# A change to a kernel

A Trainium2 kernel in raw Bass. Each change is traced through the code before it is run; then its result is given, and at the end why.

## The inputs

From the reference program:

~~~python
kernel_name = 'mk_macaron_d2_jaxref_r8_925d19'
~~~

The reference program's inputs, by name, type and shape:

~~~text
L0_attn_X: float32 [2, 1024, 128]
L0_attn_W_KQV: float32 [384, 128]
L0_attn_W_O: float32 [128, 128]
L0_ffn_weight_q: int8 [128, 128]
L0_ffn_weight_scale: float32 [128]
L0_ffn_bias: float32 [128]
L1_attn_w_q: float32 [16, 64, 128]
L1_attn_w_k: float32 [16, 64, 128]
L1_attn_w_v: float32 [16, 64, 128]
L1_attn_w_o: float32 [1024, 128]
L1_ffn_w_gate: int32 [384, 128]
L1_ffn_w_up: int32 [384, 128]
L1_ffn_w_down: int32 [128, 384]
~~~

## The kernel

This version passes the check below. Parts that the changes do not touch are left out, as marked.

~~~python
from contextlib import ExitStack
from concourse import mybir
ALU = mybir.AluOpType
ACT = mybir.ActivationFunctionType
AX = mybir.AxisListType
F32 = mybir.dt.float32
BF16 = mybir.dt.bfloat16
F16 = mybir.dt.float16
I32 = mybir.dt.int32
I64 = mybir.dt.int64
U16 = mybir.dt.uint16
P = 128
B = 2
S = 1024
T = S // P
H = 16
D0 = P // H
D1 = 64
HID = 384
HC = HID // P
GH = 4
G = B * H // GH
GB = H // GH
NP = H // 2
PAIRS = B * NP
HR = P // GH
SLOTS = 4
Q_HIGH, Q_LOW = (0, 1), 2
K_HIGH, K_LOW = (0, 2), 1
SHIFT_SLOT = 3
SHIFT_ROW = SHIFT_SLOT * D0
SHIFT_TOP = 2.0**14
QK_BOUND = 4096.0
LN_EPS = 1e-5
Q_EPS = 1e-6
MAGIC = 1.5 * 2.0**23
RSQRT_FIRST = float(0x5F3759DF)
SCALE0 = float(D0) ** -0.5
SCALE1 = float(D1) ** -0.5
W_SCALE = 1.0 / 127.0
RING = 3
SETS = 3
def blocks(t, first, n=1):
    return (t, first * P, (first + n) * P)
E_CHUNKS = [
# ... lines 46 to 55 left out
M_CHUNKS = [
# ... lines 57 to 66 left out
DIAGONAL = (0, 8)
CH = len(E_CHUNKS)
BASE = 2
ADDS = CH - BASE
def placed(chunks):
    return [[(t, a, z, sum(y - x for _, x, y in pieces[:n])) for n, (t, a, z) in enumerate(pieces)]
            for pieces in chunks]
E_PLACED, M_PLACED = placed(E_CHUNKS), placed(M_CHUNKS)
LAST_IN = [max((c, q) for c, pieces in enumerate(E_CHUNKS) for q, (t, a, z) in enumerate(pieces) if a // 512 == bank)
           for bank in range(2)]
def maxima_of(rows, chunk):
    tiles = [t for t, _, _ in M_CHUNKS[chunk]]
    if len(tiles) == 1:
        return rows[:, :, tiles[0], 4:8]
    if len(tiles) == 2:
        return rows[:, :, tiles[0]:T:4, 2:4]
    return rows[:, :, tiles[0]:tiles[-1] + 1:tiles[1] - tiles[0], int(chunk not in DIAGONAL)]
def block_view(ap, chunk):
    n = len(M_CHUNKS[chunk])
    return ap.rearrange("p h (n k c) -> p h n k c", n=n, c=P) if n == 2 else ap.rearrange("p h (k c) -> p h k c", c=P)
def summed_columns(total, chunk):
    pieces = E_CHUNKS[chunk]
    if len(pieces) == 1 or chunk in DIAGONAL:
        return total[:, :, pieces[0][1]:pieces[-1][2]]
    _, a, z = pieces[0]
    every = pieces[1][1] - a
    view = total.rearrange("p h (n c) -> p h n c", c=every)
    return view[:, :, :, a % every:a % every + z - a]
GROUP_BUFS = 6
GROUP_LEAD = 8
KQ_AT, HEADS_AT, KEPT_AT, TURN_AT = 2, 6, 1, 13
CHUNK_BUFS = 6
SUM_AT, WO_AT, REC_AT, NORM_AT, SAVE_AT = 2, 4, 6, 1, 1
LEAD = 4
RUN = 2
PROJECT_AT = (0, 1, 4)
TURN_LAG = 1
WO_EARLY = NP - 2
WO_PARTS = 4
def group_plan():
    maxes = [("gmax", g, (i, u), "V") for g in range(G) for i in range(CH) for u in range(2)]
    steps = [("gkq", 0, None, "AV")]
    for k in range(2 * CH + GROUP_LEAD):
        steps.append(maxes.pop(0))
        if k == 1:
            steps.append(("gkq", 1, None, "AV"))
        if k == 2 * CH + 2:
            steps.append(("gturn", 0, None, "A"))
    for g in range(G):
        for k in range(2 * CH):
            steps.append(("gexp", g, divmod(k, 2), "A"))
            if maxes:
                steps.append(maxes.pop(0))
            if k == KQ_AT and g + 2 < G:
                steps.append(("gkq", g + 2, None, "AV"))
            if k == HEADS_AT and g:
                steps.append(("gheads", g - 1, None, "V"))
            if k == TURN_AT and g + 1 < G:
                steps.append(("gturn", g + 1, None, "A"))
    steps.append(("gheads", G - 1, None, "V"))
    return steps
def pair_plan():
    def project(p):
        return [("pq", p, None, "AV"), ("pk", p, None, "AV"), ("pv", p, None, "A")]
    def output(b, first, last, k):
        return ("wo", b, (first, last, k), "V")
    maxes = [("max", p, i, "V") for p in range(PAIRS) for i in range(CH)]
    steps = project(0)
    later = project(1)
    for i in range(CH + LEAD):
        steps.append(maxes.pop(0))
        if i % 2 == 0 and later:
            steps.append(later.pop(0))
        if i == CH - 1 + TURN_LAG:
            steps.append(("turn", 0, None, "A"))
    for p in range(PAIRS):
        ahead = project(p + 2) if p + 2 < PAIRS else []
        for i in range(CH):
            steps.append(("exp", p, i, "A"))
            if ahead and i in PROJECT_AT:
                steps.append(ahead[PROJECT_AT.index(i)])
            if maxes:
                steps.append(maxes.pop(0))
            if i == CH - 1 - LEAD + TURN_LAG and p + 1 < PAIRS:
                steps.append(("turn", p + 1, None, "A"))
            if i == SUM_AT and p:
                steps.append(("sum", p - 1, None, "A"))
            if WO_AT <= i < WO_AT + WO_PARTS and p == NP + 1:
                steps.append(output(0, 0, NP, i - WO_AT))
            if WO_AT <= i < WO_AT + WO_PARTS and p == PAIRS - 1:
                steps.append(output(1, 0, WO_EARLY, i - WO_AT))
    steps.append(("sum", PAIRS - 1, None, "A"))
    steps += [output(1, WO_EARLY, NP, k) for k in range(WO_PARTS)]
    return steps
def norm_steps(s, b):
    return [("ln", (s, b), k, "") for k in range(5)]
def int_ffn_steps(s, b):
    norm = norm_steps(s, b)
    return norm[:3] + [("bias", (s, b), None, "")] + norm[3:] + [("xq", (s, b), None, "A"), ("imm", (s, b), None, "V")]
def turned_norm_steps(s, b):
    return norm_steps(s, b) + [("xt", (s, b), None, "A")]
def gated_steps(s, b):
    return (turned_norm_steps(s, b) + [("up", (s, b), (c, half), "AV") for c in range(HC) for half in range(2)]
            + [("down", (s, b), None, "V")])
def first_steps(b):
    rope = [[("rope", (b, half), k, "") for k in range(4)] for half in range(2)]
    return (int_ffn_steps(0, b) + turned_norm_steps(1, b) + [("qk", b, 0, "V")] + rope[0][:2] + [("v", b, None, "A")]
            + rope[0][2:] + [("qk", b, 1, "V")] + rope[1])
def middle_steps(b):
    return ([("acts", b, None, "A"), ("wo0", b, None, "V")] + int_ffn_steps(2, b) + gated_steps(3, b)
            + turned_norm_steps(4, b))
def woven(base, extra, after, gap):
    left = list(extra)
    first = [step[:3] for step in base].index(after)
    steps = []
    for n, step in enumerate(base):
        steps.append(step)
        if n >= first and (n - first) % gap == 0 and left:
            steps.append(left.pop(0))
    assert not left
    return steps
def whole_plan():
    groups = group_plan()
    groups = woven(groups, first_steps(1) + [("convert", None, None, ""), ("wmax", 1, None, ""), ("scale", 1, None, "V")],
                   ("gexp", 0, (0, 0)), 2)
    groups = woven(groups, middle_steps(0), ("gheads", GB - 1, None), 4)
    pairs = pair_plan()
    pairs = woven(pairs, middle_steps(1), ("pv", 0, None), 4)
    pairs = woven(pairs, gated_steps(5, 0), ("wo", 0, (0, NP, WO_PARTS - 1)), 6)
    return [("wmax", 0, None, ""), ("scale", 0, None, "V")] + first_steps(0) + groups + pairs + gated_steps(5, 1)
PLAN = whole_plan()
AT = {step[:3]: n for n, step in enumerate(PLAN)}
SLOT_NO = [sum(bool(step[3]) for step in PLAN[:n]) for n in range(len(PLAN))]
USER_OF = [n for n, step in enumerate(PLAN) if step[3]]
READS = {e: [sum(e in step[3] for step in PLAN[:n + 1]) for n in range(len(PLAN))] for e in "AV"}
NORM_NO = {step[1]: n for n, step in enumerate([step for step in PLAN if step[0] == "ln" and step[2] == 0])}
BIAS_NO = {step[1]: n for n, step in enumerate([step for step in PLAN if step[0] == "bias"])}
FAST = ((0, 0), (1, 0), (5, 1))
def filled(*key):
    return SLOT_NO[AT[key]] + 1
def read(e, *key):
    return READS[e][AT[key]]
def last_before(n, *kinds):
    found = [m for m in range(n) if PLAN[m][0] in kinds]
    return found[-1] if found else None
def macaron_block_kernel(nc, x, w_kqv, w_o0, w_int, w_scale, bias, w_q, w_k, w_v, w_o1, w_gate, w_up,
                         w_down, ident, rope_cos, rope_sin, cut_q, cut_k, pick, shift_rows, scratch, out):
    ctx = ExitStack()
    with ctx:
        def sb(name, shape, dt=F32):
            return ctx.enter_context(nc.sbuf_tensor(name, shape, dt))
        def sem(name):
            return ctx.enter_context(nc.semaphore(name))
        X = sb("X", [P, B, T, P])
        D = sb("D", [P, T, P])
        XTF = sb("XTF", [P, S])
# ... lines 223 to 225 left out
        W = ffn_h[:, HC - 1].rearrange("p (t c) -> p t c", t=T)
        XQ = ffn_g[:, 0].bitcast(BF16).rearrange("p (t c) -> p t c", t=T)
        XQT = ffn_g[:, 1].bitcast(BF16)
# ... lines 229 to 235 left out
        stats = sb("stats", [P, 12, T])
        wmax = [sb(f"wmax_{k}", [P, 2]) for k in range(2)]
# ... lines 238 to 271 left out
        KT, QT = ([big[:, 8192 + 1024 * r + 512 * w:8192 + 1024 * r + 512 * (w + 1)].bitcast(F16) for r in range(SETS)]
# ... lines 273 to 278 left out
        rs0 = spare[:, 768:800].rearrange("p (t h) -> p t h", t=T)
        group_buf = [by_head(buf[r]) for r in range(GROUP_BUFS)]
        OT = buf[7]
        R = [V1s[:, half].rearrange("p (t c) -> p t c", t=4) for half in range(2)]
        R2 = [big[:, 11264 + 1024 * half:11264 + 1024 * (half + 1)].rearrange("p (t c) -> p t c", t=4) for half in range(2)]
        parts = [big[:, 8192 + 2048 * r:8192 + 2048 * (r + 1)].bitcast(F16).rearrange("p (m s) -> p m s", m=4)
                 for r in range(SETS)]
        QH, QL, KH, KL = ([parts[r][:, m] for r in range(SETS)] for m in range(4))
        SQ = [big[:, 14336 + 512 * r:14336 + 512 * (r + 1)].bitcast(F16) for r in range(2)]
        sums_s = [big[:, 15360 + 512 * r:15360 + 512 * (r + 1)] for r in range(2)]
        YT = big[:, 0:8192].rearrange("p (n s) -> p n s", n=NP)
        chunk_buf = [by_head(buf[r]) for r in range(CHUNK_BUFS)]
        Psum = [by_head(V0[:, :, :, :, :].rearrange("p b t h d -> p (b t h d)")[:, 0:2 * S]), by_head(psum_1[:]),
# ... lines 292 to 297 left out
        ps = ctx.enter_context(nc.psum_tensor("ps", [P, 8, 512], F32))
        def banks(b, n):
            return ps[:, b:b + n, :].rearrange("p a c -> p (a c)")
        def slot_of(n):
            return banks(2 * (SLOT_NO[n] % RING), 2)
        def by_tile(ap):
            return ap.rearrange("p (t c) -> p t c", t=T)
        x_in = [sem(f"x_in_{b}") for b in range(B)]
        kqv_in, rope_in, w_in, k_in, c_in, wo1_in = (sem("kqv_in"), sem("rope_in"), sem("w_in"), sem("k_in"),
                                                        sem("c_in"), sem("wo1_in"))
        slots_set, wprep, converted, acc_zeroed = sem("slots_set"), sem("wprep"), sem("converted"), sem("acc_zeroed")
        slot_filled, slot_act, slot_dve = sem("slot_filled"), sem("slot_act"), sem("slot_dve")
        slot_seen = {"A": slot_act, "V": slot_dve}
        ln_mean, ln_centred, ln_squared, ln_scaled, ln_out = (sem("ln_mean"), sem("ln_centred"), sem("ln_squared"),
                                                              sem("ln_scaled"), sem("ln_out"))
        bias_added = sem("bias_added")
        wmax_ready, scale_ready, w_scaled = sem("wmax_ready"), sem("scale_ready"), sem("w_scaled")
        rope_sum, high_done, low_done, dups_done = sem("rope_sum"), sem("high_done"), sem("low_done"), sem("dups_done")
        mx0_ready, shift0_set = sem("mx0_ready"), sem("shift0_set")
        pv0, acc0_saved = sem("pv0"), sem("acc0_saved")
        pv1, acc1_saved, summed = sem("pv1"), sem("acc1_saved"), sem("summed")
        mx_ready, shift_set = sem("mx_ready"), sem("shift_set")
# ... lines 320 to 326 left out
        K_LOADS, W_LOADS, C_LOADS = 4, 7, 4
        tile = lambda t: slice(t * P, (t + 1) * P)
        def small(ap):
            return ap.unsqueeze(2).to_broadcast([P, T, P])
# ... lines 331 to 347 left out
            def reciprocals(p):
                r = p % 2
                sp.wait_ge(rec_done, p + 1)
                sp.dma_start(scratch[r], cs[:, r]).then_inc(rec_out, 16)
                sp.wait_ge(rec_out, 16 * (p + 1))
                if p:
                    sp.wait_ge(normed, p)
                for h in range(2):
                    row = scratch[r, T * h:T * (h + 1)].rearrange("t c -> (t c)").unsqueeze(0)
                    sp.dma_start(rec_b[D1 * h:D1 * (h + 1), :], row.to_broadcast([D1, S])).then_inc(rec_in, 16)
# ... lines 358 to 378 left out
        def _(pool):
# ... lines 380 to 385 left out
            g.memset(mall, 3e38)
            pool.wait_ge(slots_set, 2)
            g.memset(Ks[:, :, :, :, SHIFT_SLOT, 0:2].rearrange("p b t h d -> p (b t h) d"), SHIFT_TOP).then_inc(slots_set, 1)
            pool.wait_ge(k_in, 16 * K_LOADS)
            g.tensor_copy(idb_s[:], id_s[:])
            g.tensor_copy(wint_s[:], raw_int.bitcast(I32).rearrange("p (c two) -> p c two", two=2)[:, :, 0])
            g.tensor_copy(idh_s[:], id_s[:])
            g.tensor_scalar(bias_s[:], bias_s[:], 0.5, None, ALU.mult)
            g.tensor_scalar(wsc_s[:], wsc_s[:], 0.5, None, ALU.mult).then_inc(wprep, 1)
            pool.wait_ge(wprep, 1)
            steps = [0]
            def link(ins):
                steps[0] += 1
                ins.then_inc(pool_step, 1)
                pool.wait_ge(pool_step, steps[0])
            def norm_pair(p):
                pool.wait_ge(acc1_saved, p + 1)
                pool.wait_ge(rec_in, 32 * (p + 1))
                if p == 0:
                    pool.wait_ge(slot_filled, filled("gkq", G - 1, None))
                if p >= NP:
                    pool.wait_ge(slot_filled, filled("wo", 0, (0, NP, WO_PARTS - 1)))
                g.tensor_tensor(YT[:, p % NP], y_raw[p % 2], rec_b[:], ALU.mult).then_inc(normed, 1)
            for n, (kind, key, arg, _) in enumerate(PLAN):
                if kind == "ln" and key not in FAST:
                    s, b = key
                    no = NORM_NO[key]
                    if arg == 1:
                        pool.wait_ge(ln_mean, no + 1)
                        before = last_before(n, "xt")
                        if before is not None:
                            pool.wait_ge(slot_filled, SLOT_NO[before] + 1)
                        pool.wait_ge(ln_out, no)
                        g.tensor_tensor(D[:], X[:, b], small(stats[:, 1]), ALU.add).then_inc(ln_centred, 1)
                    if arg == 4:
                        pool.wait_ge(ln_scaled, no + 1)
                        if s in (0, 2):
                            link(g.tensor_tensor(W, D[:], small(stats[:, 8]), ALU.mult))
                            link(g.tensor_scalar(W, W, MAGIC, MAGIC, ALU.add, ALU.subtract))
                            before = last_before(n, "xq")
                            if before is not None:
                                pool.wait_ge(slot_filled, SLOT_NO[before] + 1)
                            before = last_before(n, "up")
                            if before is not None:
                                pool.wait_ge(slot_dve, READS["V"][before])
                            g.tensor_scalar(XQ, W, 127.0, -128.0, ALU.min, ALU.max).then_inc(ln_out, 1)
                        else:
                            g.tensor_tensor(D[:], D[:], small(stats[:, 4]), ALU.mult).then_inc(ln_out, 1)
                if kind == "bias":
                    pool.wait_ge(ln_centred, NORM_NO[key] + 1)
                    g.tensor_tensor(X[:, key[1]], X[:, key[1]], bias_s[:].unsqueeze(1).to_broadcast([P, T, P]),
                                    ALU.add).then_inc(bias_added, 1)
                if kind == "rope" and (1, key[0]) not in FAST:
                    b, half = key
                    if arg == 0:
                        pool.wait_ge(slot_dve, read("V", "qk", b, half))
                        g.tensor_tensor(R[half], R[half], R2[half], ALU.add).then_inc(rope_sum, 1)
                    if arg == 2:
                        pool.wait_ge(high_done, 2 * b + half + 1)
                        for w, (at, first, low) in enumerate(((Ks, K_HIGH[0], K_LOW), (Qs, Q_HIGH[0], Q_LOW))):
                            at = at[:, b, 4 * half:4 * half + 4]
# ... lines 447 to 449 left out
                if kind == "convert":
                    pool.wait_ge(w_in, 16 * W_LOADS)
                    g.tensor_scalar(wg_s[:], raw_gu, W_SCALE, None, ALU.mult)
                    g.tensor_scalar(wd_s[:], raw_d, W_SCALE, None, ALU.mult).then_inc(converted, 1)
                if kind == "exp":
# ... lines 455 to 459 left out
                    g_no = (CH - BASE) * p + arg - BASE
                    pool.wait_ge(slot_act, READS["A"][n])
                    pool.wait_ge(pv1, CH * p + BASE)
                    before = ADDS * p + arg - BASE
                    if before:
                        pool.wait_ge(summed, before)
                    dst, src = summed_columns(total, arg), chunk_buf[g_no % CHUNK_BUFS]
                    if len(dst.shape) == 4:
                        src = src.rearrange("p h (n c) -> p h n c", n=dst.shape[2])
                    g.tensor_tensor(dst, dst, src, ALU.add).then_inc(summed, 1)
                if kind == "sum" and key == PAIRS - 1:
                    for p in range(PAIRS - 2, PAIRS):
                        norm_pair(p)
        @block.scalar
        def _(act):
# ... lines 475 to 477 left out
            def copy_out(n, dst, src):
                act.wait_ge(slot_filled, SLOT_NO[n] + 1)
                a.activation(dst, src, ACT.Copy).then_inc(slot_act, 1)
            def save_heads(g):
                act.wait_ge(pv0, CH * (g + 1))
                if g:
                    act.wait_ge(slot_filled, filled("gheads", g - 1, None))
                a.activation(OT, banks(6, 2), ACT.Copy).then_inc(acc0_saved, 1)
            def save_y(p):
                act.wait_ge(pv1, CH * (p + 1))
                if p >= 2:
                    act.wait_ge(normed, p - 1)
                a.activation(y_raw[p % 2], banks(6, 2), ACT.Copy).then_inc(acc1_saved, 1)
            for n, (kind, key, arg, readers) in enumerate(PLAN):
# ... lines 492 to 567 left out
                if kind == "exp":
# ... lines 569 to 575 left out
                    else:
                        dst = chunk_buf[g_no % CHUNK_BUFS]
                        if g_no >= CHUNK_BUFS:
                            old_p, old_c = divmod(g_no - CHUNK_BUFS, CH - BASE)
                            act.wait_ge(pv1, CH * old_p + old_c + BASE + 1)
                            act.wait_ge(summed, ADDS * old_p + old_c + 1)
                    act.wait_ge(slot_filled, SLOT_NO[n] + 1)
                    a.activation(dst, by_head(slot), ACT.Exp, scale=exp_scale[1][:, 0:1]).then_inc(slot_act, 1)
                if kind == "sum":
                    if key >= 2:
# ... lines 586 to 590 left out
        def _(dve):
            v = nc.vector
            steps = [0]
            def link(ins):
                ins.then_inc(dve_step, 1)
                steps[0] += 1
                dve.wait_ge(dve_step, steps[0])
            v.memset(ones_s[:], 1.0)
            v.memset(banks(6, 2), 0.0).then_inc(acc_zeroed, 1)
            dve.wait_ge(acc_zeroed, 1)
            def norm_scalars(key, n):
                s, b = key
                total, var, r, t = stats[:, 0], stats[:, 2], stats[:, 4], stats[:, 5]
                if s in (0, 2):
                    v.tensor_reduce(stats[:, 6], D[:], AX.X, ALU.max, apply_absolute_value=True)
                dve.wait_ge(ln_squared, NORM_NO[key] + 1)
                link(v.reduce_sum(total, W, AX.X))
                link(v.tensor_scalar(var, total, 1.0 / P, LN_EPS, ALU.mult, ALU.add))
                link(v.tensor_scalar(r.bitcast(I32), var.bitcast(I32), -0.5, RSQRT_FIRST, ALU.mult, ALU.add))
                for k in range(3):
                    link(v.tensor_tensor(t, r, r, ALU.mult))
                    link(v.scalar_tensor_tensor(t, t, -0.5, var, ALU.mult, ALU.mult))
                    ins = v.scalar_tensor_tensor(r, t, 1.5, r, ALU.add, ALU.mult)
                    if k < 2:
                        link(ins)
                if s in (0, 2):
                    link(ins)
                    xs, inv = stats[:, 7], stats[:, 9]
                    link(v.tensor_tensor(xs, stats[:, 6], r, ALU.mult))
                    link(v.tensor_scalar(xs, xs, Q_EPS, 1.0 / 127.0, ALU.max, ALU.mult))
                    link(v.reciprocal(inv, xs))
                    ins = v.tensor_tensor(stats[:, 8], r, inv, ALU.mult)
                ins.then_inc(ln_scaled, 1)
            for n, (kind, key, arg, readers) in enumerate(PLAN):
                slot = slot_of(n)
                if kind == "wmax":
# ... lines 627 to 629 left out
                    else:
                        dve.wait_ge(w_in, 16 * W_LOADS)
                        w = wqkv1[:, 0:2]
                    v.tensor_reduce(wmax[key][:], w, AX.X, ALU.max, apply_absolute_value=True).then_inc(wmax_ready, 1)
                if kind == "scale":
                    total, scales, back = wsum[key], qk_scale[key], exp_scale[key]
                    dve.wait_ge(slot_filled, SLOT_NO[n] + 1)
                    v.tensor_scalar(total[:], slot[:, 0:2], 1e-15, None, ALU.max).then_inc(slot_dve, 1)
                    dve.wait_ge(slot_dve, READS["V"][n])
                    link(v.reciprocal(total[:], total[:]))
                    link(v.tensor_scalar(total[:], total[:], QK_BOUND / float(P) ** 0.5, None, ALU.mult))
# ... lines 641 to 645 left out
                if kind == "ln":
                    s, b = key
                    no = NORM_NO[key]
                    if arg == 0:
                        if s == 0:
                            dve.wait_ge(x_in[b], 16)
                        if no:
                            dve.wait_ge(ln_centred, no)
                        link(v.reduce_sum(stats[:, 0], X[:, b], AX.X))
                        v.tensor_scalar(stats[:, 1], stats[:, 0], -1.0 / P, None, ALU.mult).then_inc(ln_mean, 1)
                    if arg == 1 and key in FAST:
                        dve.wait_ge(ln_mean, no + 1)
                        before = last_before(n, "xt")
                        if before is not None:
                            dve.wait_ge(slot_filled, SLOT_NO[before] + 1)
                        v.tensor_tensor(D[:], X[:, b], small(stats[:, 1]), ALU.add).then_inc(ln_centred, 1)
                    if arg == 3:
                        if no:
                            dve.wait_ge(ln_out, no)
                        dve.wait_ge(ln_centred, no + 1)
                        norm_scalars(key, n)
                    if arg == 4 and key in FAST:
                        dve.wait_ge(ln_scaled, no + 1)
                        if s in (0, 2):
                            link(v.tensor_tensor(W, D[:], small(stats[:, 8]), ALU.mult))
                            link(v.tensor_scalar(W, W, MAGIC, MAGIC, ALU.add, ALU.subtract))
                            v.tensor_scalar(XQ, W, 127.0, -128.0, ALU.min, ALU.max).then_inc(ln_out, 1)
                        else:
                            v.tensor_tensor(D[:], D[:], small(stats[:, 4]), ALU.mult).then_inc(ln_out, 1)
                if kind == "imm":
                    b = key[1]
                    dve.wait_ge(slot_filled, SLOT_NO[n] + 1)
                    dve.wait_ge(wprep, 1)
                    for t in range(T):
                        ins = v.scalar_tensor_tensor(W[:, t], by_tile(slot)[:, t], stats[:, 7, t:t + 1], wsc_s[:],
                                                     ALU.mult, ALU.mult)
                    ins.then_inc(slot_dve, 1)
                    dve.wait_ge(slot_dve, READS["V"][n])
                    dve.wait_ge(bias_added, BIAS_NO[key] + 1)
                    link(v.tensor_tensor(X[:, b], X[:, b], W, ALU.add))
                if kind in ("wo0", "down"):
                    b = key if kind == "wo0" else key[1]
                    dve.wait_ge(slot_filled, SLOT_NO[n] + 1)
                    v.scalar_tensor_tensor(X[:, b], by_tile(slot), 1.0 if kind == "wo0" else 0.25, X[:, b], ALU.mult,
                                           ALU.add).then_inc(slot_dve, 1)
                    dve.wait_ge(slot_dve, READS["V"][n])
                if kind == "up":
                    c, half = arg
                    dve.wait_ge(slot_act, READS["A"][n])
                    if arg == (0, 0):
                        dve.wait_ge(converted, 1)
                        before = last_before(n, "down")
                        if before is not None:
                            dve.wait_ge(slot_filled, SLOT_NO[before] + 1)
                    gate = ffn_g[:, (2 * c + half) % 2]
                    link(v.scalar_tensor_tensor(gate, gate, 1.0, slot[:, 0:512], ALU.add, ALU.mult))
                    v.tensor_tensor(ffn_h[:, c, 512 * half:512 * half + 512], gate, slot[:, 512:1024],
                                    ALU.mult).then_inc(slot_dve, 1)
                if kind == "qk":
                    b, half = key, arg
                    dve.wait_ge(slot_filled, SLOT_NO[n] + 1)
                    if (b, half) == (0, 0):
                        dve.wait_ge(rope_in, 32)
# ... lines 709 to 714 left out
                    for odd in range(2):
                        sines = sinT[:, t0:t0 + 4, odd:D0:2].unsqueeze(2).to_broadcast([P, 4, 2 * H, D0 // 2])
                        ins = v.tensor_tensor(r2[:, :, :, odd:D0:2], kq[:, :, :, 1 - odd:D0:2], sines, ALU.mult)
                    ins.then_inc(slot_dve, 1)
                if kind == "rope" and (1, key[0]) in FAST:
                    b, half = key
# ... lines 721 to 759 left out
                if kind == "max":
# ... lines 761 to 764 left out
                    if arg == CH - 1:
                        dve.wait_ge(slot_dve, READS["V"][n])
                        link(v.tensor_reduce(mxc[:, r], mxb[:, r], AX.X, ALU.min))
                        link(v.tensor_scalar(mxh[:, r, :, 0], mxc[:, r], 1.0 / SHIFT_TOP, None, ALU.mult))
# ... lines 769 to 774 left out
                if kind == "wo":
                    k = arg[2]
                    at = X[:, key, 2 * k:2 * k + 2]
                    dve.wait_ge(slot_filled, SLOT_NO[n] + 1)
                    v.tensor_tensor(at, slot[:, 0:2 * P].rearrange("p (t c) -> p t c", t=2), at,
                                    ALU.add).then_inc(slot_dve, 1)
                    if k == WO_PARTS - 1:
                        dve.wait_ge(slot_dve, READS["V"][n])
        @block.tensor
        def _(pe):
            te = nc.tensor
            def weigh_group(g, i, n):
                pe.wait_ge(slot_act, READS["A"][n])
                if i == 0 and g:
                    pe.wait_ge(acc0_saved, g)
                for q, (t, a0, a1, off) in enumerate(E_PLACED[i]):
                    bank = a0 // 512
                    for j in range(GH):
                        src = group_buf[(2 * CH * g + 2 * i + j // 2) % GROUP_BUFS][:, j % 2, off:off + a1 - a0]
                        ins = te.matmul(ps[HR * j:HR * j + D0 + 1, 6 + bank, a0 - 512 * bank:a1 - 512 * bank],
                                        V0[:, g // GB, t, GH * (g % GB) + j], src, start=i < BASE and q == 0,
                                        stop=(i, q) == LAST_IN[bank], tile_position=(0, HR * j))
                ins.then_inc(pv0, 1)
            def weigh_pair(p, c, n):
                pe.wait_ge(slot_act, READS["A"][n])
                if c == 0 and p:
                    pe.wait_ge(acc1_saved, p)
                g_no = (CH - BASE) * p + c - BASE
                for q, (t, a0, a1, off) in enumerate(E_PLACED[c]):
                    bank = a0 // 512
                    for h in range(2):
                        if c < BASE:
                            src = Psum[p % SETS][:, h, a0:a1]
                        else:
                            src = chunk_buf[g_no % CHUNK_BUFS][:, h, off:off + a1 - a0]
                        ins = te.matmul(ps[h * D1:(h + 1) * D1, 6 + bank, a0 - 512 * bank:a1 - 512 * bank],
                                        V1[p % SETS][:, t, h * D1:(h + 1) * D1], src, start=c < BASE and q == 0,
                                        stop=(c, q) == LAST_IN[bank], tile_position=(0, h * D1))
                ins.then_inc(pv1, 1)
            def cut_blocks(slot, cut):
                for j in range(2):
                    for h in range(2):
                        rows = slice(h * D1, (h + 1) * D1)
                        at = slot[:, 512 * h:512 * h + 512].rearrange("p (k j c) -> p k j c", k=4, j=2)[:, :, j]
                        ins = te.matmul(at, cut[rows, j], pick1[rows].unsqueeze(1).to_broadcast([D1, 4, D1]),
                                        start=False, stop=j == 1)
                return ins
            def group_scores(slot, pieces, u, still, moving, cut):
                for q, (t, a0, a1, off) in enumerate(pieces):
                    for h in range(2):
                        rows = slice(HR * (2 * u + h), HR * (2 * u + h + 1))
                        ins = te.matmul(slot[:, 512 * h + off:512 * h + off + a1 - a0], still[rows, tile(t)],
                                        moving[rows, a0:a1], start=q == 0, stop=cut is None and q == len(pieces) - 1)
                return ins if cut is None else cut_blocks(slot, cut)
            def pair_scores(slot, pieces, products, cut):
                for q, (t, a0, a1, off) in enumerate(pieces):
                    made = products(t, a0, a1)
                    for k, (still, moving) in enumerate(made):
                        for h in range(2):
                            rows = slice(h * D1, (h + 1) * D1)
                            ins = te.matmul(slot[:, 512 * h + off:512 * h + off + a1 - a0], still[rows], moving[rows],
                                            start=q == 0 and k == 0,
                                            stop=cut is None and q == len(pieces) - 1 and k == len(made) - 1)
                return ins if cut is None else cut_blocks(slot, cut)
            waiting = None
            pair_waiting = []
            for n, (kind, key, arg, readers) in enumerate(PLAN):
                if not readers:
                    continue
                slot = slot_of(n)
                if SLOT_NO[n] >= RING:
                    before = USER_OF[SLOT_NO[n] - RING]
                    for e in PLAN[before][3]:
                        pe.wait_ge(slot_seen[e], READS[e][before])
                if kind == "scale":
                    pe.wait_ge(wmax_ready, key + 1)
                    ins = te.matmul(slot[:, 0:2], ones_s[:], wmax[key][:], start=True, stop=True)
                if kind == "xq":
                    pe.wait_ge(ln_out, NORM_NO[key] + 1)
                    pe.wait_ge(wprep, 1)
                    for t in range(T):
                        ins = te.transpose(slot[:, t * P // 2:(t + 1) * P // 2].bitcast(BF16), XQ[:, t], idb_s[:])
                if kind == "imm":
                    pe.wait_ge(slot_act, read("A", "xq", key, None))
                    for t in range(T):
                        ins = te.matmul(slot[:, tile(t)], XQT[:, tile(t)], wint_s[:], start=True, stop=True)
                if kind == "xt":
                    pe.wait_ge(ln_out, NORM_NO[key] + 1)
                    for t in range(T):
                        ins = te.transpose(slot[:, tile(t)], D[:, t], id_s[:])
                if kind == "acts":
                    pe.wait_ge(slot_dve, read("V", "gheads", GB * (key + 1) - 1, None))
                    for t in range(T):
                        ins = te.transpose(slot[:, tile(t)], acts[:, key, t], id_s[:])
                if kind == "wo0":
                    pe.wait_ge(slot_act, read("A", "acts", key, None))
                    pe.wait_ge(w_in, 16 * W_LOADS)
                    for t in range(T):
                        ins = te.matmul(slot[:, tile(t)], XTF[:, tile(t)], wo0_s[:], start=True, stop=True)
                if kind in ("qk", "v"):
                    pe.wait_ge(slot_act, read("A", "xt", (1, key), None))
                    pe.wait_ge(w_scaled, 1)
                    if kind == "qk":
# ... lines 878 to 898 left out
                if kind == "gkq":
                    if key % GB == 0:
                        pe.wait_ge(dups_done, 2 * (key // GB + 1))
                        pe.wait_ge(low_done, 2 * (key // GB + 1))
                        pe.wait_ge(slots_set, 3)
                    for w, stack in enumerate((Ks, Qs)):
# ... lines 905 to 907 left out
                if kind == "gmax":
                    i, u = arg
                    if (i, u) == (0, 0):
                        if key == 0:
                            pe.wait_ge(c_in, 16 * C_LOADS)
                        for e in "AV":
                            pe.wait_ge(slot_seen[e], read(e, "gkq", key, None))
                    r = key % SETS
                    ins = group_scores(slot, M_PLACED[i], u, QT[r], KT[r], cutq if i in DIAGONAL else None)
# ... lines 917 to 923 left out
                        if key == 0:
                            pe.wait_ge(acc_zeroed, 1)
                    r = key % SETS
                    ins = group_scores(slot, E_PLACED[arg[0]], arg[1], KT[r], QT[r],
                                       cutk if arg[0] in DIAGONAL else None)
                if kind == "gheads":
                    if waiting:
                        if key == G - 1:
                            weigh_group(*waiting)
                            waiting = None
                    pe.wait_ge(acc0_saved, key + 1)
                    for t in range(T):
                        ins = te.transpose(slot[:, tile(t)], OT[:, tile(t)], id_s[:])
                if kind in ("pq", "pk"):
                    pe.wait_ge(slot_act, read("A", "xt", (4, key // NP), None))
                    pe.wait_ge(w_scaled, 2)
                    m = key % NP
# ... lines 941 to 948 left out
                if kind == "max":
                    r = key % SETS
                    if arg == 0:
                        pe.wait_ge(slot_act, read("A", "pk", key, None))
                    ins = pair_scores(slot, M_PLACED[arg], lambda t, a0, a1: [(QH[r][:, tile(t)], KH[r][:, a0:a1])],
                                      cutq if arg in DIAGONAL else None)
# ... lines 955 to 958 left out
                if kind == "exp":
                    r = key % SETS
                    if arg == 0:
                        pe.wait_ge(slot_dve, read("V", "pk", key, None))
                        pe.wait_ge(shift_set, 16 * (key + 1))
                    ins = pair_scores(slot, E_PLACED[arg], lambda t, a0, a1: [
                        (KH[r][:, tile(t)], QH[r][:, a0:a1]), (KH[r][:, tile(t)], QL[r][:, a0:a1]),
                        (KL[r][:, tile(t)], QH[r][:, a0:a1]), (shr, SQ[key % 2][:, a0:a1])],
                                      cutk if arg in DIAGONAL else None)
                if kind == "sum":
                    if key == PAIRS - 1:
                        for chunk in pair_waiting:
                            weigh_pair(*chunk)
                        pair_waiting = []
                    pe.wait_ge(summed, ADDS * (key + 1))
                    for c in range(4):
                        h, half = divmod(c, 2)
                        ins = te.matmul(slot[32 * c:32 * c + 32, 0:512], ones_s[:, 0:32],
                                        Psum[key % SETS][:, h, 512 * half:512 * half + 512], start=True, stop=True,
                                        tile_position=(0, 32 * c))
                if kind == "wo":
                    first, last, k = arg
                    pe.wait_ge(normed, key * NP + last)
                    pe.wait_ge(wo1_in, 16)
                    for m in range(first, last):
                        for t in range(2):
                            ins = te.matmul(slot[:, tile(t)], YT[:, m, tile(2 * k + t)], wo1_s[:, m],
                                            start=m == first and t == 0, stop=m == last - 1, skip_group_check=True)
                ins.then_inc(slot_filled, 1)
                if kind == "gexp" and arg[1] == 1:
                    if waiting:
                        weigh_group(*waiting)
                    waiting = (key, arg[0], n)
                if kind == "exp":
                    if len(pair_waiting) == RUN or arg == 0:
                        for chunk in pair_waiting:
                            weigh_pair(*chunk)
                        pair_waiting = []
                    pair_waiting.append((key, arg, n))
def _constants():
    import numpy as np
    eye = np.eye(P, dtype=np.float32)
    inv_freq = np.float32(1.0) / np.float32(10000.0) ** (np.arange(0, D0, 2, dtype=np.float32) / np.float32(D0))
    ang = np.arange(S, dtype=np.float32)[:, None] * inv_freq[None, :]
    cos = np.repeat(np.cos(ang), 2, axis=1)
    sin = np.repeat(np.sin(ang), 2, axis=1)
    sin[:, 0::2] *= -1
    by_tile = lambda a: np.ascontiguousarray(a.reshape(T, P, -1).transpose(1, 0, 2)).astype(np.float32)
    at64, cut = np.arange(P)[:, None, None] % D1, D1 * np.arange(2)[None, :, None]
    lane = np.arange(P)[None, None, :]
    bits = lambda a: (np.ascontiguousarray(a, dtype=np.float32).view(np.uint32) >> 16).astype(np.uint16)
    return {
        "ident": eye,
        "rope_cos": by_tile(cos),
        "rope_sin": by_tile(sin),
        "cut_q": bits(np.where(cut + at64 > lane, np.float32(-1e30), np.float32(0))),
        "cut_k": bits(np.where(lane > cut + at64, np.float32(-1e30), np.float32(0))),
        "pick": bits(np.arange(P)[:, None] % D1 == np.arange(D1)[None, :]),
        "shift_rows": bits(np.where(np.arange(P)[:, None] % 32 == 0, np.float32(SHIFT_TOP), np.float32(0))
                           * np.ones((1, P), np.float32)),
    }
def kernel(L0_attn_X, L0_attn_W_KQV, L0_attn_W_O, L0_ffn_weight_q, L0_ffn_weight_scale, L0_ffn_bias,
# ... lines 1021 to 1024 left out
    def lay(a):
        return np.ascontiguousarray(a)
# ... lines 1027 to 1043 left out
    args = [nc.dram_tensor(f"in_{n}_dram", a.shape, mybir.dt.from_np(a.dtype), kind="ExternalInput").ap()
            for n, a in arrays.items()]
    args.append(nc.dram_tensor("scratch_dram", (2, 2 * T, P), F32, kind="Internal").ap())
    args.append(nc.dram_tensor("out_0_dram", (B * S, P), F32, kind="ExternalOutput").ap())
# ... lines 1048 to 1051 left out
~~~

## The check

Each version is built for the chip and then run in the instruction-level simulator with its race detector on. The run must end, and the outputs must be finite and agree with the reference within bounds. A version can fail by a data race, a semaphore race, a deadlock, NaN or inf, wrong values, a read of memory that it has not written, or a refusal by the build. The simulator fills memory that was never written with NaN and refuses most reads of bytes that still belong to an earlier tile.

## Change 1, to the kernel above

~~~diff
--- before.py
+++ after.py
@@ -1,4 +1,5 @@
 from contextlib import ExitStack
+from itertools import accumulate
 from concourse import mybir
 ALU = mybir.AluOpType
 ACT = mybir.ActivationFunctionType
@@ -98,7 +99,7 @@
 CHUNK_BUFS = 6
 SUM_AT, WO_AT, REC_AT, NORM_AT, SAVE_AT = 2, 4, 6, 1, 1
 LEAD = 4
-RUN = 2
+GROUP_LAG, PAIR_LAG = 5, 3
 PROJECT_AT = (0, 1, 4)
 TURN_LAG = 1
 WO_EARLY = NP - 2
@@ -159,10 +160,11 @@
     steps += [output(1, WO_EARLY, NP, k) for k in range(WO_PARTS)]
     return steps
 def norm_steps(s, b):
-    return [("ln", (s, b), k, "") for k in range(5)]
+    return [("ln", (s, b), k, "") for k in range(6)]
 def int_ffn_steps(s, b):
     norm = norm_steps(s, b)
-    return norm[:3] + [("bias", (s, b), None, "")] + norm[3:] + [("xq", (s, b), None, "A"), ("imm", (s, b), None, "V")]
+    return (norm[:3] + [("bias", (s, b), None, "")] + norm[3:]
+            + [("xq", (s, b), None, "A"), ("imm", (s, b), None, "V"), ("intadd", (s, b), None, "")])
 def turned_norm_steps(s, b):
     return norm_steps(s, b) + [("xt", (s, b), None, "A")]
 def gated_steps(s, b):
@@ -175,32 +177,41 @@
 def middle_steps(b):
     return ([("acts", b, None, "A"), ("wo0", b, None, "V")] + int_ffn_steps(2, b) + gated_steps(3, b)
             + turned_norm_steps(4, b))
-def woven(base, extra, after, gap):
+def woven(base, extra, after, gaps):
+    at = [step[:3] for step in base].index(after)
+    places = [at + sum(gaps[:k + 1]) for k in range(len(extra))]
+    steps = []
     left = list(extra)
-    first = [step[:3] for step in base].index(after)
-    steps = []
     for n, step in enumerate(base):
+        while left and places[len(extra) - len(left)] <= n:
+            steps.append(left.pop(0))
         steps.append(step)
-        if n >= first and (n - first) % gap == 0 and left:
-            steps.append(left.pop(0))
-    assert not left
-    return steps
+    return steps + left
+def even(gap, n):
+    return (gap,) * n
 def whole_plan():
-    groups = group_plan()
-    groups = woven(groups, first_steps(1) + [("convert", None, None, ""), ("wmax", 1, None, ""), ("scale", 1, None, "V")],
-                   ("gexp", 0, (0, 0)), 2)
-    groups = woven(groups, middle_steps(0), ("gheads", GB - 1, None), 4)
-    pairs = pair_plan()
-    pairs = woven(pairs, middle_steps(1), ("pv", 0, None), 4)
-    pairs = woven(pairs, gated_steps(5, 0), ("wo", 0, (0, NP, WO_PARTS - 1)), 6)
-    return [("wmax", 0, None, ""), ("scale", 0, None, "V")] + first_steps(0) + groups + pairs + gated_steps(5, 1)
+    lead = len(PAIR_STEPS[:[step[:3] for step in PAIR_STEPS].index(("exp", 0, 0))])
+    base = woven(group_plan(), PAIR_STEPS[:lead], ("gexp", G - 1, (0, 0)), PAIR_GAPS) + PAIR_STEPS[lead:]
+    base = woven(base, first_steps(1) + [("convert", None, None, ""), ("wmax", 1, None, ""), ("scale", 1, None, "V")],
+                 ("gexp", 0, (0, 0)), FIRST_GAPS)
+    base = woven(base, middle_steps(0), ("gheads", GB - 1, None), MIDDLE_GAPS[0])
+    base = woven(base, middle_steps(1), ("gheads", G - 1, None), MIDDLE_GAPS[1])
+    base = woven(base, gated_steps(5, 0), ("wo", 0, (0, NP, WO_PARTS - 1)), GATED_GAPS)
+    return [("wmax", 0, None, ""), ("scale", 0, None, "V")] + first_steps(0) + base + gated_steps(5, 1)
+PAIR_STEPS = pair_plan()
+PAIR_GAPS = even(1, 40)
+FIRST_GAPS = even(2, 48)
+MIDDLE_GAPS = (even(2, 60), even(3, 60))
+GATED_GAPS = even(6, 20)
 PLAN = whole_plan()
 AT = {step[:3]: n for n, step in enumerate(PLAN)}
-SLOT_NO = [sum(bool(step[3]) for step in PLAN[:n]) for n in range(len(PLAN))]
+SLOT_NO = [0] + list(accumulate(int(bool(step[3])) for step in PLAN))
 USER_OF = [n for n, step in enumerate(PLAN) if step[3]]
-READS = {e: [sum(e in step[3] for step in PLAN[:n + 1]) for n in range(len(PLAN))] for e in "AV"}
+READS = {e: list(accumulate(int(e in step[3]) for step in PLAN)) for e in "AV"}
 NORM_NO = {step[1]: n for n, step in enumerate([step for step in PLAN if step[0] == "ln" and step[2] == 0])}
 BIAS_NO = {step[1]: n for n, step in enumerate([step for step in PLAN if step[0] == "bias"])}
+INT_NO = {step[1]: n for n, step in enumerate([step for step in PLAN if step[0] == "intadd"])}
+ADD_FAST = ((0, 0), (2, 1))
 FAST = ((0, 0), (1, 0), (5, 1))
 def filled(*key):
     return SLOT_NO[AT[key]] + 1
@@ -282,7 +293,7 @@
         R = [V1s[:, half].rearrange("p (t c) -> p t c", t=4) for half in range(2)]
         R2 = [big[:, 11264 + 1024 * half:11264 + 1024 * (half + 1)].rearrange("p (t c) -> p t c", t=4) for half in range(2)]
         parts = [big[:, 8192 + 2048 * r:8192 + 2048 * (r + 1)].bitcast(F16).rearrange("p (m s) -> p m s", m=4)
-                 for r in range(SETS)]
+                 for r in (2, 1, 0)]
         QH, QL, KH, KL = ([parts[r][:, m] for r in range(SETS)] for m in range(4))
         SQ = [big[:, 14336 + 512 * r:14336 + 512 * (r + 1)].bitcast(F16) for r in range(2)]
         sums_s = [big[:, 15360 + 512 * r:15360 + 512 * (r + 1)] for r in range(2)]
@@ -310,7 +321,7 @@
         slot_seen = {"A": slot_act, "V": slot_dve}
         ln_mean, ln_centred, ln_squared, ln_scaled, ln_out = (sem("ln_mean"), sem("ln_centred"), sem("ln_squared"),
                                                               sem("ln_scaled"), sem("ln_out"))
-        bias_added = sem("bias_added")
+        ln_summed, bias_added, int_added = sem("ln_summed"), sem("bias_added"), sem("int_added")
         wmax_ready, scale_ready, w_scaled = sem("wmax_ready"), sem("scale_ready"), sem("w_scaled")
         rope_sum, high_done, low_done, dups_done = sem("rope_sum"), sem("high_done"), sem("low_done"), sem("dups_done")
         mx0_ready, shift0_set = sem("mx0_ready"), sem("shift0_set")
@@ -417,7 +428,7 @@
                             pool.wait_ge(slot_filled, SLOT_NO[before] + 1)
                         pool.wait_ge(ln_out, no)
                         g.tensor_tensor(D[:], X[:, b], small(stats[:, 1]), ALU.add).then_inc(ln_centred, 1)
-                    if arg == 4:
+                    if arg == 5:
                         pool.wait_ge(ln_scaled, no + 1)
                         if s in (0, 2):
                             link(g.tensor_tensor(W, D[:], small(stats[:, 8]), ALU.mult))
@@ -431,6 +442,10 @@
                             g.tensor_scalar(XQ, W, 127.0, -128.0, ALU.min, ALU.max).then_inc(ln_out, 1)
                         else:
                             g.tensor_tensor(D[:], D[:], small(stats[:, 4]), ALU.mult).then_inc(ln_out, 1)
+                if kind == "intadd" and key not in ADD_FAST:
+                    pool.wait_ge(slot_dve, read("V", "imm", key, None))
+                    pool.wait_ge(bias_added, BIAS_NO[key] + 1)
+                    g.tensor_tensor(X[:, key[1]], X[:, key[1]], W, ALU.add).then_inc(int_added, 1)
                 if kind == "bias":
                     pool.wait_ge(ln_centred, NORM_NO[key] + 1)
                     g.tensor_tensor(X[:, key[1]], X[:, key[1]], bias_s[:].unsqueeze(1).to_broadcast([P, T, P]),
@@ -601,10 +616,6 @@
             def norm_scalars(key, n):
                 s, b = key
                 total, var, r, t = stats[:, 0], stats[:, 2], stats[:, 4], stats[:, 5]
-                if s in (0, 2):
-                    v.tensor_reduce(stats[:, 6], D[:], AX.X, ALU.max, apply_absolute_value=True)
-                dve.wait_ge(ln_squared, NORM_NO[key] + 1)
-                link(v.reduce_sum(total, W, AX.X))
                 link(v.tensor_scalar(var, total, 1.0 / P, LN_EPS, ALU.mult, ALU.add))
                 link(v.tensor_scalar(r.bitcast(I32), var.bitcast(I32), -0.5, RSQRT_FIRST, ALU.mult, ALU.add))
                 for k in range(3):
@@ -649,6 +660,8 @@
                     if arg == 0:
                         if s == 0:
                             dve.wait_ge(x_in[b], 16)
+                        elif s in (1, 3):
+                            dve.wait_ge(int_added, INT_NO[s - 1, b] + 1)
                         if no:
                             dve.wait_ge(ln_centred, no)
                         link(v.reduce_sum(stats[:, 0], X[:, b], AX.X))
@@ -663,8 +676,16 @@
                         if no:
                             dve.wait_ge(ln_out, no)
                         dve.wait_ge(ln_centred, no + 1)
+                        if s in (0, 2):
+                            v.tensor_reduce(stats[:, 6], D[:], AX.X, ALU.max, apply_absolute_value=True)
+                        dve.wait_ge(ln_squared, no + 1)
+                        v.reduce_sum(stats[:, 0], W, AX.X).then_inc(ln_summed, 1)
+                    if arg == 4:
+                        if no:
+                            dve.wait_ge(ln_out, no)
+                        dve.wait_ge(ln_summed, no + 1)
                         norm_scalars(key, n)
-                    if arg == 4 and key in FAST:
+                    if arg == 5 and key in FAST:
                         dve.wait_ge(ln_scaled, no + 1)
                         if s in (0, 2):
                             link(v.tensor_tensor(W, D[:], small(stats[:, 8]), ALU.mult))
@@ -680,9 +701,10 @@
                         ins = v.scalar_tensor_tensor(W[:, t], by_tile(slot)[:, t], stats[:, 7, t:t + 1], wsc_s[:],
                                                      ALU.mult, ALU.mult)
                     ins.then_inc(slot_dve, 1)
-                    dve.wait_ge(slot_dve, READS["V"][n])
+                if kind == "intadd" and key in ADD_FAST:
+                    dve.wait_ge(slot_dve, read("V", "imm", key, None))
                     dve.wait_ge(bias_added, BIAS_NO[key] + 1)
-                    link(v.tensor_tensor(X[:, b], X[:, b], W, ALU.add))
+                    v.tensor_tensor(X[:, key[1]], X[:, key[1]], W, ALU.add).then_inc(int_added, 1)
                 if kind in ("wo0", "down"):
                     b = key if kind == "wo0" else key[1]
                     dve.wait_ge(slot_filled, SLOT_NO[n] + 1)
@@ -797,8 +819,8 @@
                 ins.then_inc(pv0, 1)
             def weigh_pair(p, c, n):
                 pe.wait_ge(slot_act, READS["A"][n])
-                if c == 0 and p:
-                    pe.wait_ge(acc1_saved, p)
+                if c == 0:
+                    pe.wait_ge(acc1_saved if p else acc0_saved, p or G)
                 g_no = (CH - BASE) * p + c - BASE
                 for q, (t, a0, a1, off) in enumerate(E_PLACED[c]):
                     bank = a0 // 512
@@ -836,8 +858,10 @@
                                             start=q == 0 and k == 0,
                                             stop=cut is None and q == len(pieces) - 1 and k == len(made) - 1)
                 return ins if cut is None else cut_blocks(slot, cut)
-            waiting = None
-            pair_waiting = []
+            later = []
+            def weigh(fills, slots):
+                while later and later[0][1] + slots <= fills:
+                    (weigh_group, weigh_pair)[later[0][0] == "exp"](*later.pop(0)[2:])
             for n, (kind, key, arg, readers) in enumerate(PLAN):
                 if not readers:
                     continue
@@ -927,10 +951,9 @@
                     ins = group_scores(slot, E_PLACED[arg[0]], arg[1], KT[r], QT[r],
                                        cutk if arg[0] in DIAGONAL else None)
                 if kind == "gheads":
-                    if waiting:
-                        if key == G - 1:
-                            weigh_group(*waiting)
-                            waiting = None
+                    if key == G - 1:
+                        while later:
+                            weigh_group(*later.pop(0)[2:])
                     pe.wait_ge(acc0_saved, key + 1)
                     for t in range(T):
                         ins = te.transpose(slot[:, tile(t)], OT[:, tile(t)], id_s[:])
@@ -967,9 +990,8 @@
                                       cutk if arg in DIAGONAL else None)
                 if kind == "sum":
                     if key == PAIRS - 1:
-                        for chunk in pair_waiting:
-                            weigh_pair(*chunk)
-                        pair_waiting = []
+                        while later:
+                            weigh_pair(*later.pop(0)[2:])
                     pe.wait_ge(summed, ADDS * (key + 1))
                     for c in range(4):
                         h, half = divmod(c, 2)
@@ -986,15 +1008,11 @@
                                             start=m == first and t == 0, stop=m == last - 1, skip_group_check=True)
                 ins.then_inc(slot_filled, 1)
                 if kind == "gexp" and arg[1] == 1:
-                    if waiting:
-                        weigh_group(*waiting)
-                    waiting = (key, arg[0], n)
+                    later.append((kind, SLOT_NO[n], key, arg[0], n))
                 if kind == "exp":
-                    if len(pair_waiting) == RUN or arg == 0:
-                        for chunk in pair_waiting:
-                            weigh_pair(*chunk)
-                        pair_waiting = []
-                    pair_waiting.append((key, arg, n))
+                    later.append((kind, SLOT_NO[n], key, arg, n))
+                if later:
+                    weigh(SLOT_NO[n], GROUP_LAG if later[0][0] == "gexp" else PAIR_LAG)
 def _constants():
     import numpy as np
     eye = np.eye(P, dtype=np.float32)
~~~

### Trace

1. The diff, in order.
 - `accumulate` imported. `RUN` becomes `GROUP_LAG, PAIR_LAG = 5, 3`.
 - `norm_steps` has 6 parts; `int_ffn_steps` gains an `intadd` step without a slot.
 - `woven` takes gap tuples; `whole_plan` starts pair 0 and 1 work inside group 7; `SLOT_NO` and `READS` are prefix sums.
 - `INT_NO`, `ADD_FAST` are new. `parts` is listed for r in (2, 1, 0).
 - Semaphores `ln_summed`, `int_added` are new. Pool and DVE norm branches move to arg 5; the variance sum stays at arg 3, now outside `norm_scalars`; the scalars move to arg 4.
 - `weigh_pair` waits at c == 0 for p == 0 too (banks 6, 7). A `later` list replaces `waiting` and `pair_waiting`.

2. Prefix sums. `SLOT_NO[n]` was the count over `PLAN[:n]`; `[0] + accumulate` gives the same, with one unused extra entry. `READS` is inclusive both ways. Both agree.

3. Plan lengths. Exp chunks hold 4 of the 36 causal blocks, which suggests CH = 9, as `DIAGONAL = (0, 8)` also does; the lists themselves are left out. Lead steps: 3 + 13 + 3 + 1 = 20, with 40 gaps. First: 10 + 7 + 11 + 3 = 31 of 48. Middle: 2 + 10 + 14 + 7 = 33 of 60. Gated: 14 of 20. No place runs out of gaps, and leftovers are appended.

4. Are producers still ahead of pair 0? `middle_steps(0)` starts after `gheads` 3 in group 4 and spans 66 base steps at about 39 per group, so `xt (4,0)` falls before group 7. `scale 1` ends about 62 steps after `gexp (0,(0,0))`. `gkq 4` comes about 82 steps after it, with rope of batch 1 before it. For batch 1, 33 x 3 = 99 steps after `gheads` 7 end before `pq 8`, which is about 138 pair steps in. Order holds.

5. Group 7 tail: there are no gmax steps left (144 - 26 = 118 run out in group 6). The base is gexp 0 to 6, gheads 6, gexp 7 to 17, gheads 7. One lead step precedes each after the first, and one follows gheads 7. Exp (0,0) stays after gheads 7.

6. Do the pair operands overwrite group 7's? KT/QT of r = 7 % 3 = 1 are words 9216 to 10240 of `big`. `parts` index 0 is now 12288 to 14336 and index 1 is 10240 to 12288. Neither touches 9216 to 10240. Set 2 (10240 to 11264) was last used by group 5, whose TensorE reads precede the `pq 1` fill; the Trainium skill states that matmuls complete in program order. R2 (11264 to 13312) was last used by rope of batch 1. Index 2 (8192 to 10240) is written by pair 2, after exp (0,0). With the old order, pair 1 would have hit 10240 to 12288 as well, but pair 0 would have hit 8192 to 10240; the reversal closes that.

7. Does something else live in 13312 to 14336 or in SQ[0] (14336 to 14848) through gheads 7? `rs0 = spare[:, 768:800]` could serve gheads 6 and 7, and the definition of `spare` is in left-out lines. V1 set 0 and the group maxima are likewise partly left out. This stays an open risk, without a finding.

8. Chunk and group buffers share `buf`. Exp (0,2) has g_no 0 and no reuse wait in the printed branch. It waits for its own slot, filled after gheads 7, and gheads 7 runs `while later: weigh_group(...)` first. All group reads are past. Psum[0] lies in V0, also read only by those weighings. Closed.

9. Can the group lag deadlock? ACT writing gexp k may need the chunk whose second gexp is at most k-5. In the tightest case gexps are consecutive slots: chunk slot s, gexp k at s+5. After that fill, `s + 5 <= fills` holds and the chunk is weighed, before the ring stops PE at s+8. Across groups 6 to 7 the slots run: last gexp s, gexp0 s+1, pq0 s+2, gexp1 s+3, pk0 s+4, gexp2 s+5. Filling s+5 needs only s+2, pq0, read. If ACT saves heads before gexp1 (KEPT_AT 1; the placement is left out), pq0 is already read and the weighing follows. No cycle appears.

10. Pair lag. Last chunk at slot s, then max, exp0, pq at s+3: filling s+3 needs slot s read. For the last pair, s+1, s+2 and s+3 are exps 0, 1, 2; s+3 again needs only s. The chunk is weighed, `pv1` reaches CH*p, save_y proceeds. Then c == 0 of the next pair waits `acc1_saved` p. For p = 0, `acc0_saved >= 8` was already met by gheads 7. The final sum flushes the list before `summed`. Closed.

11. Split norm. Arg 3 waits `ln_centred`, reduces D to stats 6, waits `ln_squared`, and writes stats 0 with `ln_summed`. Arg 4 waits `ln_summed no + 1` before reading stats 0. Stats 6 comes from an earlier instruction on the same FIFO queue, and its reader follows the `ln_summed` wait and many links. Arg 5 overwrites W for s in (0, 2) and D for the other norms, after `ln_scaled`. Stats 1 was consumed before `ln_centred`. ACT's square is among left-out lines; only arg 2 is free for it, and arg 2 keeps its number.

12. `intadd`. Imm writes W on DVE; both adders wait `read("V", "imm", key, None)`, the full count, then `bias_added`. The result is signalled by `int_added`. Counts: (0,0) DVE 1, (0,1) Pool 2, (2,0) Pool 3, (2,1) DVE 4. Can two increments swap? Norm (1,0) waits for 1 on DVE before imm (0,1); norm (1,1) waits for 2; norm (3,0) waits for 3 before DVE's own fourth. So each increment is chained behind the previous wait. W's next writer, the square of s+1, follows `ln_centred`, which follows `ln_mean`, which follows `int_added`. X gets no reader earlier than that. GpSimd touches only SBUF here, which suits it.

13. Does Pool block itself? `intadd (2,0)` needs DVE's imm, which needs PE's imm and ACT's xq, all earlier in plan order. Norm (3,0) on DVE waits for Pool, whose earlier plan steps need only loads and steps earlier in plan order. `norm_pair` begins later and its plan order is kept. No cycle.

14. Tuples in `later` unpack to (key, chunk, n), as both functions take them. No group and pair entries mix, because gheads 7 empties the list.

15. Weighing: no printed line fails. The riskiest new access is pair 0 and 1 operands written while group 7 is still read; `for r in (2, 1, 0)` keeps them off words 9216 to 10240. The residue is the unseen aliases of step 7, which would show as wrong values or a race. The forecast is a pass with moderate confidence.

Verdict before the run: it passes the check (chance of passing: 68 in 100).

### Result

The version passed the check.

## Why change 1 passed

A near version deadlocked:

~~~text
DeadlockException: Deadlock detected!
simulate(): machine quiescent with 18 timeline(s) still parked — deadlock:
  core 0 I-1392: parked on SemWait { wait: SyncWait { sync_type: semaphore, id: 112, ant_name: Some("slot_filled"), wait_mode: sem_ge_imm, wait_value: Some(320), wait_reg: None }, receive_overhead_ns: 8 }
  core 0 I-3024: parked on SemWait { wait: SyncWait { sync_type: semaphore, id: 113, ant_name: Some("slot_act"), wait_mode: sem_ge_imm, wait_value: Some(159), wait_reg: None }, receive_overhead_ns: 7 }
[cut]
~~~

From that version to this one:

~~~diff
--- before.py
+++ after.py
@@ -202,5 +202,5 @@
 PAIR_GAPS = even(1, 40)
 FIRST_GAPS = even(2, 48)
-MIDDLE_GAPS = (even(3, 60), even(3, 60))
+MIDDLE_GAPS = (even(2, 60), even(3, 60))
 GATED_GAPS = even(6, 20)
 PLAN = whole_plan()
~~~

`pq` 0 is the step that the near version broke. It now sits inside group 7, and TensorE there runs `pe.wait_ge(slot_act, read("A", "xt", (4, key // NP), None))`. TensorE takes the plan in order, so `xt` (4, 0) must stand before `pq` 0. That rule comes from the code.

`middle_steps(0)` has 33 steps counted from `gheads` 3, and `xt` (4, 0) is the last. From `gheads` 3, 23 + 39 + 30 = 92 steps finish groups 4 to 6. So `gexp` (7, (0, 0)) is at +93 and `pq` 0 at +94. With `even(3, 60)` the `xt` goes before +99, after `pq` 0, and TensorE waits for ACT's read of a fill later in its own queue. `MIDDLE_GAPS = (even(2, 60), even(3, 60))` puts it at +66.

The near version's message agrees. Recounting its plan with nine chunks, 319 slots precede `pq` 0, so its fill is 320, the value I-1392 waits for. ACT's read of `pq` 0 is number 159, the value I-3024 waits for. The read of `xt` (4, 0) would be number 164. The two printed waits are likely consumers of `pq` 0. TensorE's own wait is not among the printed lines.

The trace in hindsight. Step 4 decided it: the `middle_steps(0)` span of 66 base steps ends before group 7, and group 7's first `gexp` is at +93. The near version's waits 320 and 159 fit a recount with CH = 9, which step 3 had only inferred because the chunk lists are left out. Step 7 rested on the left-out definition of `spare`, and part of step 9 on the left-out placement of `KEPT_AT`. The pass settles both for the simulator only, and a chip is not run.

To carry over. When a change weaves steps into a plan by gaps, compute the position of the last producer step and of the first step that waits for it on the same in-order queue; here +66 or +99 against +94.
